# A change to a kernel

A Trainium2 kernel in raw Bass. Each change is traced through the code before it is run; then its result is given, and at the end why.

## The inputs

The reference program's inputs, by name, type and shape:

~~~text
L0_attn_Z_in: float32 [4, 256, 256]
L0_attn_A_l: float32 [32, 32]
L0_attn_r_l: float32 [1]
L0_attn_B_l: float32 [32, 32]
L0_attn_C_l: float32 [32, 32]
L0_ffn_rn_pre1: float32 [256]
L0_ffn_rn_pre2: float32 [256]
L0_ffn_rn_post1: float32 [256]
L0_ffn_rn_post2: float32 [256]
L0_ffn_rn_post: float32 [256]
L0_ffn_w_gate: float32 [256, 1024]
L0_ffn_w_up: float32 [256, 1024]
L0_ffn_w_down: float32 [1024, 256]
L0_ffn_router_w: float32 [256, 8]
L0_ffn_router_scale: float32 [256]
L0_ffn_per_expert_scale: float32 [8]
L0_ffn_we_gate: float32 [8, 256, 128]
L0_ffn_we_up: float32 [8, 256, 128]
L0_ffn_we_down: float32 [8, 128, 256]
L1_attn_w_dkv: float32 [128, 256]
L1_attn_w_q: float32 [256, 256]
L1_attn_w_uk: float32 [256, 128]
L1_attn_w_uv: float32 [256, 128]
L1_attn_w_o: float32 [256, 256]
L1_ffn_wg: float32 [256, 8]
L1_ffn_w1: float32 [8, 128, 256]
L1_ffn_w2: float32 [8, 256, 128]
~~~

## The kernel

This version passes the check below. Parts that the changes do not touch are left out, as marked.

~~~python
from collections import namedtuple
from contextlib import ExitStack
import concourse.bass as bass
from concourse import mybir
F32 = mybir.dt.float32
F32R = mybir.dt.float32r
U32 = mybir.dt.uint32
ALU = mybir.AluOpType
ACT = mybir.ActivationFunctionType
AX = mybir.AxisListType
P = 128
D = 256
TOKENS = 1024
TILES = TOKENS // P
BT = 4
BLK = BT * P
KC = D // P
E = 8
J0 = 8
U0 = J0 + E
U1 = E
LN_EPS = 1e-5
RMS_EPS = 1e-6
ROOT = float(D) ** -0.5
SA = 32
HEADS = 16
HD = D // HEADS
SLOT = 32
SEQ = 256
LAG = 2
STAGES = ["ffn0", "attn0", "ffn0", "ffn1", "attn1", "ffn1"]
WA = 2 * D + 2 * P + D + D + 2 * D
W_Q, W_C, W_K, W_V, W_O = 0, 2 * D, 3 * D, 4 * D, 5 * D
ROWS = 3 * HD
STEP = 64
Stage = namedtuple("Stage", "s kind p k before after d0 d1")
FAR = 3.0e38
NA = 3
N_SETUP = 6
def program(nc, x_in, w0, w1, wr, pre, posts, att0, r0, ident_in, cap_in, iota_in, wa, sel_in, bias_in, out,
            stages=STAGES):
    with ExitStack() as ctx:
        def sb(name, shape, dt=F32):
            return ctx.enter_context(nc.sbuf_tensor(name, shape, dt))
        def sem(name):
            return ctx.enter_context(nc.semaphore(name))
        ps = ctx.enter_context(nc.psum_tensor("ps", [P, 8, 512], F32))
# ... lines 48 to 53 left out
        NST = 2
        stage = sb("stage", [P, NST, 3 * D])
        stage1 = stage
        wr_raw = sb("wr_raw", [P, 2, KC, E])
        wr_h = sb("wr_h", [P, 2, KC, P], F32R)
        wr_l = sb("wr_l", [P, 2, KC, P], F32R)
        pre_c = sb("pre_c", [P, 3, KC])
        post_b = sb("post_b", [P, 3 * D + E])
        ident = sb("ident", [P, P])
        cap_c = sb("cap_c", [P, 1])
        iota_b = sb("iota_b", [P, BT * E])
        gel = sb("gel", [P, 2, BLK])
        act32 = sb("act32", [P, 2, BLK])
        ah = sb("ah", [P, NA, BLK], F32R)
        al = sb("al", [P, NA, BLK], F32R)
        macc = sb("macc", [P, BT, D])
        comb = sb("comb", [P, BT, D])
        tmp = sb("tmp", [P, BT, D])
        sq = sb("sq", [P, BT, D], mybir.dt.bfloat16)
        bn = sb("bn", [P, BT, 6])
        mv = sb("mv", [P, BT, 2])
        zs = sb("zs", [P, BT])
        zs_e = sb("zs_e", [P, BT])
        half = sb("half", [P, BT])
        ssq = sb("ssq", [P, 3, BT])
        ssq_e = sb("ssq_e", [P, 3, BT])
        rinv = sb("rinv", [P, 3, BT])
        small = sb("small", [SA, BLK])
        lgt = small[0:E, :]
        pxs = small[:, :].rearrange("p (s d) -> p s d", s=2)
        lg = sb("lg", [P, BT, E])
        mx = sb("mx", [P, BT, 8])
        mi = sb("mi", [P, BT, 8], U32)
        mif = sb("mif", [P, BT, 8])
        lsh = sb("lsh", [P, BT, E])
        lex = sb("lex", [P, BT, E])
        eq = sb("eq", [P, BT, E, 4])
        selm = sb("selm", [P, BT, E])
        em = sb("em", [P, BT, E])
        esum = sb("esum", [P, BT])
        erec = sb("erec", [P, BT])
        gs = sb("gs", [P, BT, E])
        gs1 = sb("gs1", [P, BT, E])
        aff = sb("aff", [P, 2, BT, E])
        a0 = sb("a0", [SA, 3 * SA])
        r0c = sb("r0c", [P, 1])
        m0 = sb("m0", [P, 2, P])
        pt = sb("pt", [SA, SA])
        macc1 = gel[:, :, :].rearrange("p s (t d) -> p (s t) d", d=D)
        mt = gel[:, :, :].rearrange("p s (c d) -> p s c d", c=2)
        att = act32[:, :, :].rearrange("p s (c d) -> p s c d", c=2)
        with ExitStack() as first:
            def sb0(name, shape, dt=F32R):
                return first.enter_context(nc.sbuf_tensor(name, shape, dt))
            w0u_h = sb0("w0u_h", [P, U0, KC, 2, P])
            w0u_l = sb0("w0u_l", [P, U0, KC, 2, P])
            w0d_h = sb0("w0d_h", [P, U0, D])
            w0d_l = sb0("w0d_l", [P, U0, D])
        wa_h = sb("wa_h", [P, WA], F32R)
        wa_l = sb("wa_l", [P, WA], F32R)
        sel = sb("sel", [P, 4, 4, P], F32R)
        bias = sb("bias", [P, 3 * P])
        ch = sb("ch", [P, BLK], F32R)
        cl = sb("cl", [P, BLK], F32R)
        qh = sb("qh", [P, 2, BLK], F32R)
        ql = sb("ql", [P, 2, BLK], F32R)
        kh, kl = ah, al
        qs = sb("qs", [P, HEADS // 2, BLK], F32R)
        ks = sb("ks", [P, HEADS // 2, BLK], F32R)
        va = sb("va", [P, BT, HEADS, SLOT])
        pb = sb("pb", [P, 3, 3 * P])
        pbt = sb("pbt", [P, 2, 4, 3 * P])
        wa_raw = va[:, :, :, :].rearrange("p t h s -> p (t h s)")[:, 0:WA]
        sel_raw = pbt[:, :, :, :].rearrange("p g j q -> p (g j q)")[:, 0:16 * P]
        ot = [b[:, :, :].rearrange("p s (g q) -> p (s g) q", q=SEQ) for b in (gel, act32)]
        on = comb[:, 0:2, :]
        oth = sb("oth", [P, 2, KC, P], F32R)
        otl = sb("otl", [P, 2, KC, P], F32R)
        mark = sb("mark", [P, 1])
        nmin = sb("nmin", [P, 4, 2])
        rec = sb("rec", [P, 2, HEADS])
        x_in_s = [sem(f"x_loaded{b}") for b in range(2)]
        ident_s = sem("ident_loaded")
        pre_s = sem("pre_weights_loaded")
        const_s = sem("consts_loaded")
        stage_s = [sem(f"stage_loaded{i}") for i in range(NST)]
        out_s = sem("out_stored")
        setup_pool = sem("setup_pool")
        wr_split = sem("router_split")
        w_hi = sem("weights_hi")
        w_lo = sem("weights_lo")
        bn_s = sem("ln_stats")
        mv_s = sem("ln_mean_var")
        zse_s = sem("ln_var_eps")
        zs_s = sem("ln_scale")
        z_s = sem("z_ready")
        zt_s = sem("zt_ready")
        zh_s = sem("zh_ready")
        zl_s = sem("zl_ready")
        gu_s = sem("gate_up_ready")
        gelu_s = sem("gelu_ready")
        prod_s = sem("prod_ready")
        ah_s = sem("act_hi_ready")
        al_s = sem("act_lo_ready")
        down_s = sem("down_ready")
        acc_s = sem("moe_accumulated")
        h1_s = sem("hidden1_ready")
        ah1_s = sem("hidden1_hi_ready")
        al1_s = sem("hidden1_lo_ready")
        down1_s = sem("down1_ready")
        lgt_ps_s = sem("logits_t_in_psum")
        lgt_s = sem("logits_t_ready")
        lg_ps_s = sem("logits_in_psum")
        tk = sem("topk_steps")
        lsh_s = sem("logits_shifted")
        lex_s = sem("logits_exp")
        dsq_s = sem("dense_squares")
        msq_s = sem("moe_squares")
        csq_s = sem("sum_squares")
        rms_e_s = sem("rms_eps_added")
        rd_s = sem("dense_rms_ready")
        rm_s = sem("moe_rms_ready")
        rc_s = sem("sum_rms_ready")
        dn_s = sem("dense_normed")
        mn_s = sem("moe_normed")
        comb_s = sem("sum_ready")
        fin_s = sem("ffn_out_ready")
        x_s = [sem(f"x_done{b}") for b in range(2)]
        a0_set = sem("attn0_setup")
        pt_ps_s = sem("attn0_bc_in_psum")
        mt_ps_s = sem("attn0_mt_in_psum")
        mt_s = sem("attn0_mt")
        px_s = sem("attn0_px")
        sc_ps_s = sem("attn0_scores_in_psum")
        att_s = sem("attn0_relu")
        attz_s = sem("attn0_corner")
        xz_s = sem("attn0_xz")
        o0_s = sem("attn0_out_in_psum")
        upd_s = sem("attn0_updated")
# ... lines 193 to 213 left out
        exp_s = sem("probs_ready")
        t_ps = sem("probs_t_in_psum")
        ptd_s = sem("probs_t_by_dve")
        pta_s = sem("probs_t_by_act")
        pv_ps = sem("pv_in_psum")
        ot_s = sem("out_t_ready")
        ob_ps = sem("out_back_in_psum")
        rec_s = sem("softmax_reciprocal")
# ... lines 222 to 240 left out
        def zt_count(p):
            return sum(1 for st in plan if st.kind != "attn0" for b in range(2) if st.p + b <= p)
        def units(st, b, kind):
            return {"ffn0": U0, "ffn1": U1}[kind] * ({"ffn0": st.d0, "ffn1": st.d1}[kind] + b * (st.kind == kind))
        def before(st, b):
            return st.kind if b else st.before
        blocks_before_attn1 = [st.d1 for st in plan if st.kind == "attn1"][0] if "attn1" in stages else 0
        def prepare_at(st, b):
            return 5 if b == 0 else 4
        last_ffn0 = max(st.s for st in plan if st.kind == "ffn0")
        WL = 4
        TK = 11
        by_act = (1, 3)
        def copied(hd):
            mine = [j for j in range(4) if (j in by_act) == (hd % 4 in by_act)]
            return pta_s if hd % 4 in by_act else ptd_s, len(mine) * (hd // 4) + mine.index(hd % 4) + 1
        def turn_bank(hd):
            return (3, 4, 6)[hd % 3]
        def out_bank(n, t):
            return 5 if t and n % 2 else 7
        @block.sync
        def _(sp):
            def load_x(b):
                sp.dma_start(x[:, BT * b:BT * (b + 1), :],
                             x_in[BLK * b:BLK * (b + 1), :].rearrange("(t p) d -> p t d", p=P)).then_inc(x_in_s[b], 16)
# ... lines 266 to 285 left out
        def _(pool):
# ... lines 287 to 307 left out
            def rms(i, squares, ready, fb, mul, add):
                pool.wait_ge(squares, fb + 1)
                nc.gpsimd.tensor_scalar(ssq_e[:, i, :], ssq[:, i, :], mul, add, ALU.mult, ALU.add).then_inc(rms_e_s, 1)
                state["rms"] += 1
                pool.wait_ge(rms_e_s, state["rms"])
                nc.gpsimd.tensor_tensor(rinv[:, i, :], ssq_e[:, i, :], half[:, :], ALU.pow).then_inc(ready, 1)
            def moe_rms(fb):
                rms(1, msq_s, rm_s, fb, 1.0 / D, RMS_EPS)
            def sum_rms(fb):
                rms(2, csq_s, rc_s, fb, 4.0 / D, 4.0 * RMS_EPS)
# ... lines 318 to 340 left out
            for st in plan:
                for b in range(2):
# ... lines 343 to 346 left out
                    if st.kind == "ffn0":
                        rms(0, dsq_s, rd_s, st.k + b, 1.0 / D, RMS_EPS)
                    if st.kind == "ffn0" and not (b and st.after == "ffn1"):
                        moe_rms(st.k + b)
                        sum_rms(st.k + b)
# ... lines 352 to 357 left out
        def _(pe):
            def split3(o, lh, ll, rh, rl, start, stop, **kw):
                pe.matmul(o, lh, rh, start=start, stop=False, **kw)
                pe.matmul(o, ll, rh, start=False, stop=False, **kw)
                return pe.matmul(o, lh, rl, start=False, stop=stop, **kw)
            def transposes(p):
                pe.wait_ge(z_s, p + 1)
                if p == 0:
                    pe.wait_ge(ident_s, 16)
                for kc in range(KC):
                    for t in range(BT):
                        mm = pe.transpose(ps[:, kc, t * P:(t + 1) * P], z2[:, p % 2, t, kc * P:(kc + 1) * P],
                                          ident[:, :])
                mm.then_inc(zt_s, 1)
            def logits_t(which, bank, first):
                if first:
                    pe.wait_ge(wr_split, 1)
                for kc in range(KC):
                    mm = split3(ps[:, bank, :], wr_h[:, which, kc, :], wr_l[:, which, kc, :],
                                zh[:, kc, :], zl[:, kc, :], kc == 0, kc == KC - 1)
                mm.then_inc(lgt_ps_s, 1)
            def logits(bank, n):
                pe.wait_ge(lgt_s, n + 1)
                for t in range(BT):
                    mm = pe.transpose(ps[:, bank, t * E:(t + 1) * E], lgt[:, t * P:(t + 1) * P], ident[0:E, 0:E])
                mm.then_inc(lg_ps_s, 1)
            def left_downs(st, b):
                if before(st, b) == "ffn0":
                    for i in (LAG, 1):
                        down0(units(st, b, "ffn0") - i)
                if before(st, b) == "ffn1":
                    for i in (LAG, 1):
                        down1(units(st, b, "ffn1") - i)
            def block_start(st, b):
                if before(st, b) == "ffn0":
                    pe.wait_ge(prod_s, units(st, b, "ffn0") - 1)
                if before(st, b) == "ffn1":
                    pe.wait_ge(ah1_s, units(st, b, "ffn1"))
                if before(st, b) != "attn1":
                    transposes(st.p + b)
                left_downs(st, b)
            def split_ready(p):
                pe.wait_ge(zh_s, zt_count(p))
                pe.wait_ge(zl_s, zt_count(p))
# ... lines 402 to 452 left out
            def ffn1(st):
                k = st.k
                for b in range(2):
                    for c in range(U1):
                        n, fb = U1 * (k + b) + c, k + b
                        last_out = before(st, b) == "attn1"
                        if c == 0:
# ... lines 460 to 466 left out
                            if fb:
                                pe.wait_ge(tk, TK * routed["ffn1", fb - 1] + 1)
                            logits_t(1, 3, not f0)
                            if last_out:
                                out_turn(3, 0)
# ... lines 472 to 478 left out
                        if n >= 3:
                            pe.wait_ge(ah1_s, n - 2)
                        for kc in range(KC):
                            mm = split3(ps[:, n % 3, :], w1_h[:, c, kc * P:(kc + 1) * P], w1_l[:, c, kc * P:(kc + 1) * P],
                                        zh[:, kc, :], zl[:, kc, :], kc == 0, kc == KC - 1)
                        mm.then_inc(h1_s, 1)
                        if c == 1:
                            logits(3, routed["ffn1", fb])
                        if c >= LAG:
                            down1(n - LAG)
            def down1(n):
                c, slot = n % U1, (U0 * f0 + n) % NA
                pe.wait_ge(al1_s, n + 1)
                if f0 or n >= 2:
                    pe.wait_ge(acc_s, E * f0 + n - 1)
                if "attn1" in stages and n == U1 * 2:
                    pe.wait_ge(yt_s, 8)
                for t in range(BT):
                    mm = split3(ps[:, 6 - 2 * (n % 2) + t // 2, (t % 2) * D:(t % 2 + 1) * D],
                                ah[:, slot, t * P:(t + 1) * P], al[:, slot, t * P:(t + 1) * P],
                                w1_h[:, c, D:], w1_l[:, c, D:], True, True)
                mm.then_inc(down1_s, 1)
            def attn1(st):
                p = st.p
                for b in range(2):
                    block_start(st, b)
                    if b:
                        out_back(1, 0)
                        out_back(1, 1)
                    pe.wait_ge(wal_s, WL)
                    pe.wait_ge(sel_s, 1)
                    split_ready(p + b)
                    for m in range(2):
                        for kc in range(KC):
                            w = W_Q + kc * D + m * P
                            mm = split3(ps[:, 2 + m, :], wa_h[:, w:w + P], wa_l[:, w:w + P], zh[:, kc, :], zl[:, kc, :],
                                        kc == 0, kc == KC - 1)
                        mm.then_inc(q_ps, 1)
                        if b:
                            for t in range(2):
                                (out_project if m else out_turn)(1, t)
                    for kc in range(KC):
                        w = W_C + kc * P
                        mm = split3(ps[:, 0, :], wa_h[:, w:w + P], wa_l[:, w:w + P], zh[:, kc, :], zl[:, kc, :],
                                    kc == 0, kc == KC - 1)
                    mm.then_inc(c_ps, 1)
                    for s in range(4):
                        stack(b, s)
                    pe.wait_ge(ch_s, b + 1)
                    pe.wait_ge(cl_s, b + 1)
                    if b:
                        pe.wait_ge(yt_s, 4)
                    for m in range(2):
                        w = W_K + m * P
                        split3(ps[:, 5 + m, :], wa_h[:, w:w + P], wa_l[:, w:w + P], ch[:, :], cl[:, :], True, True)\
                            .then_inc(k_ps, 1)
                    for t in range(BT):
                        mm = split3(ps[:, 7 * (1 - t // 2), (t % 2) * D:(t % 2 + 1) * D], ch[:, t * P:(t + 1) * P],
                                    cl[:, t * P:(t + 1) * P], wa_h[:, W_V:W_V + D], wa_l[:, W_V:W_V + D], True, True)
                    mm.then_inc(v_ps, 1)
                    for s in range(4, HEADS):
                        stack(b, s)
                    pe.wait_ge(sta_s, 8 * (b + 1))
                    pe.wait_ge(std_s, 8 * (b + 1))
                    pe.wait_ge(v_s, b + 1)
                    for hb in range(2 * HEADS):
                        hd = 2 * HEADS * b + hb
                        scores(hd)
                        if hb >= 2:
                            probs_turn(hd - 2)
                        if hb % 4 == 3 and hb >= 7:
                            pv(hd // 4 - 1)
                        for i, (at, step) in enumerate(zip((5, 7, 10, 12, 14), 2 * (out_back, out_turn, out_project))):
                            if hb == HEADS + at:
                                step(2 * b, i // 3)
                    probs_turn(2 * HEADS * (b + 1) - 2)
                    probs_turn(2 * HEADS * (b + 1) - 1)
                    out_project(2 * b, 1)
                    if b == 0 or st.after:
                        transposes(p + b + 1)
                    pv(8 * (b + 1) - 1)
                if st.after != "ffn1":
                    for step in (out_back, out_turn, out_project):
                        step(3, 0)
                        step(3, 1)
            def stack(b, s):
                half, i = divmod(s, HEADS // 2)
                m, pair = divmod(i, 4)
                if half == 0:
                    pe.wait_ge(qh_s, 2 * b + m + 1)
                    pe.wait_ge(ql_s, 2 * b + m + 1)
                else:
                    pe.wait_ge(kh_s, 2 * b + m + 1)
                    pe.wait_ge(kl_s, 2 * b + m + 1)
                if s == 2:
                    pe.wait_ge(ql_s, 2 * b + 2)
                if s == 3 and b == 0:
                    pe.wait_ge(acc_s, E * f0 + U1 * blocks_before_attn1)
                if s >= 4:
                    done = (HEADS * b + s - 4) // 2 + 1
                    pe.wait_ge(std_s if s % 2 else sta_s, done)
                hi, lo = (qh, ql) if half == 0 else (kh, kl)
                pe.matmul(ps[:, 1 + s % 4, :], sel[:, 2 * half, pair, :], hi[:, m, :], start=True, stop=False)
                pe.matmul(ps[:, 1 + s % 4, :], sel[:, 2 * half + 1, pair, :], lo[:, m, :], start=False, stop=True)\
                  .then_inc(st_ps, 1)
            def scores(hd):
                t0, h = (hd // HEADS % 2) * SEQ, hd % HEADS
                r0, r1 = STEP * (h % 2), STEP * (h % 2) + ROWS
                if hd >= 3:
                    pe.wait_ge(exp_s, hd - 2)
                pe.matmul(ps[:, hd % 3, 0:P], qs[r0:r1, h // 2, t0:t0 + P], ks[r0:r1, h // 2, t0:t0 + P],
                          start=True, stop=True)
                pe.matmul(ps[:, hd % 3, P:3 * P], qs[r0:r1, h // 2, t0 + P:t0 + 2 * P],
                          ks[r0:r1, h // 2, t0:t0 + 2 * P], start=True, stop=True).then_inc(s_ps, 1)
            def probs_turn(hd):
                pe.wait_ge(exp_s, hd + 1)
                if hd >= 3:
                    pe.wait_ge(*copied(hd - 3))
                for c in range(3):
                    mm = pe.transpose(ps[:, turn_bank(hd), c * P:(c + 1) * P], pb[:, hd % 3, c * P:(c + 1) * P],
                                      ident[:, :])
                mm.then_inc(t_ps, 1)
            def pv(g):
                n, gi = divmod(g, 4)
                for j in (2, 3):
                    pe.wait_ge(*copied(4 * g + j))
                if g >= 2:
                    pe.wait_ge(ot_s, g - 1)
                for c in range(2):
                    for j in range(4):
                        o = ps[SLOT * j:SLOT * (j + 1), 5, g % 2 * SEQ + c * P:(g % 2 + 1) * SEQ]
                        mm = pe.matmul(o, va[:, 2 * (n % 2) + c, 4 * gi + j, :],
                                       pbt[:, g % 2, j, c * SEQ:SEQ + c * P], start=c == 0, stop=c == 1,
                                       skip_group_check=True, tile_position=(0, SLOT * j))
                mm.then_inc(pv_ps, 1)
            def out_back(n, t):
                pe.wait_ge(ot_s, 4 * (n + 1))
                if n:
                    pe.wait_ge(yt_s, 2 * n + t * (1 - n % 2))
                elif t:
                    pe.wait_ge(yt_s, 1)
                else:
                    pe.wait_ge(v_s, 1)
                for g in range(4):
                    mm = pe.transpose(ps[:, out_bank(n, t), g * P:(g + 1) * P], ot[n % 2][:, g, t * P:(t + 1) * P],
                                      ident[:, :])
                mm.then_inc(ob_ps, 1)
            def out_turn(n, t):
                pe.wait_ge(on_s, 2 * n + t + 1)
                for kc in range(KC):
                    mm = pe.transpose(ps[:, out_bank(n, t), kc * P:(kc + 1) * P], on[:, t, kc * P:(kc + 1) * P],
                                      ident[:, :])
                mm.then_inc(o2_ps, 1)
            def out_project(n, t):
                pe.wait_ge(oth_s, 2 * n + t + 1)
                pe.wait_ge(otl_s, 2 * n + t + 1)
                for kc in range(KC):
                    w = W_O + kc * D
                    mm = split3(ps[:, out_bank(n, t), 0:D], oth[:, t, kc, :], otl[:, t, kc, :],
                                wa_h[:, w:w + D], wa_l[:, w:w + D], kc == 0, kc == KC - 1)
                mm.then_inc(y_ps, 1)
            def attn0(st):
                p, k = st.p, st.k
                left_downs(st, 0)
                pe.wait_ge(prod_s, U0 * st.d0)
                for b in range(2):
                    z = z2[:, (p + b) % 2, :, :]
                    pe.wait_ge(z_s, p + b + 1)
                    pe.wait_ge(a0_set, 3)
                    if b:
                        pe.wait_ge(mt_s, k + 2)
                        pe.wait_ge(px_s, k + 2)
                    for i in range(2):
                        for c in range(2):
                            for t in range(2):
                                pe.matmul(ps[:, i, c * D + t * P:c * D + (t + 1) * P],
                                          z[:, 2 * i + t, c * P:(c + 1) * P], m0[:, t, :], start=True, stop=True)
                        pe.matmul(ps[0:SA, 2 + i, 0:D], pt[:, :], z[0:SA, 2 * i, :], start=True, stop=True)\
                          .then_inc(mt_ps_s, 1)
                    if b:
                        pe.wait_ge(att_s, k + 2)
                    else:
                        pe.wait_ge(acc_s, E * st.d0)
                    for i in range(2):
                        pe.wait_ge(px_s, k + 2 * b + i + 1)
                        for c in range(2):
                            mm = pe.matmul(ps[:, 4 + i, c * D:(c + 1) * D], z[0:SA, 2 * i, c * P:(c + 1) * P],
                                           pxs[:, i, :], start=True, stop=True)
                        mm.then_inc(sc_ps_s, 1)
                    if b:
                        pe.wait_ge(x_s[0], st.s + 1)
                        if st.after:
                            pe.wait_ge(mt_s, k + 4)
                            transposes(p + 2)
                    for i in range(2):
                        pe.wait_ge(mt_s, k + 2 * b + i + 1)
# ... lines 675 to 689 left out
        def _(act):
            def weights_hi(u):
                act.wait_ge(stage_s[u % NST], 16 * (u // NST + 1))
                raw = stage[:, u % NST, :]
                if u < U0:
                    if u == 0:
                        act.wait_ge(pre_s, 16)
                    for kc in range(KC):
                        nc.scalar.activation(w0u_h[:, u, kc, :, :], raw[:, kc * D:(kc + 1) * D], ACT.Copy,
                                             scale=pre_c[:, int(u >= J0), kc:kc + 1])
                    nc.scalar.activation(w0d_h[:, u, :], raw[:, 2 * D:3 * D], ACT.Copy).then_inc(w_hi, 1)
                else:
                    nc.scalar.activation(w1_h[:, u - U0, :], raw[:, 0:2 * D], ACT.Copy).then_inc(w_hi, 1)
            def z_hi(p):
                act.wait_ge(zt_s, zt_count(p))
                for kc in range(KC):
                    a = nc.scalar.activation(zh[:, kc, :], ps[:, kc, :], ACT.Copy)
                a.then_inc(zh_s, 1)
            def squares(i, src, wait, before, done, fb):
                act.wait_ge(*wait)
                if before[1]:
                    act.wait_ge(*before)
                for t in range(BT):
                    a = nc.scalar.activation(sq[:, t, :], src(t), ACT.Square, accum_out=ssq[:, i, t:t + 1])
                a.then_inc(done, 1)
            def logits_t_out(n, bank):
                act.wait_ge(lgt_ps_s, n + 1)
                nc.scalar.activation(lgt, ps[0:E, bank, :], ACT.Copy).then_inc(lgt_s, 1)
            def exps(n):
                act.wait_ge(lsh_s, n + 1)
                nc.scalar.activation(lex[:, :, :], lsh[:, :, :], ACT.Exp).then_inc(lex_s, 1)
            def gelu(n):
                act.wait_ge(gu_s, n + 1)
                if n >= 2:
                    act.wait_ge(prod_s, n - 1)
                nc.scalar.activation(gel[:, n % 2, :], ps[:, 2 * (n % 2), :], ACT.Gelu_apprx_tanh).then_inc(gelu_s, 1)
            def act_hi(n):
                act.wait_ge(prod_s, n + 1)
                if n >= NA:
                    act.wait_ge(down_s, n - NA + 1)
                nc.scalar.activation(ah[:, n % NA, :], act32[:, n % 2, :], ACT.Copy).then_inc(ah_s, 1)
            def moe_squares(fb):
                squares(1, lambda t: macc[:, t, :], (acc_s, E * (fb + 1)), (dsq_s, fb + 1), msq_s, fb)
            def sum_squares(fb):
                squares(2, lambda t: comb[:, t, :], (comb_s, fb + 1), (msq_s, fb + 1), csq_s, fb)
            def left_hi(st, b):
                if before(st, b) == "ffn0":
                    act_hi(units(st, b, "ffn0") - 1)
# ... lines 738 to 761 left out
                            exps(routed["ffn0", fb])
                        if c == J0 + 1:
                            squares(0, lambda t: ps[:, 4 + t // 2, (t % 2) * D:(t % 2 + 1) * D],
                                    (down_s, U0 * fb + J0), (csq_s, fb), dsq_s, fb)
                if st.after is None:
                    act_hi(U0 * (k + 2) - 1)
                    moe_squares(k + 1)
                    sum_squares(k + 1)
            def ffn1(st):
                p, k = st.p, st.k
                for b in range(2):
                    for c in range(U1):
                        n, fb = U1 * (k + b) + c, k + b
                        if c == 0:
                            left_hi(st, b)
                            if before(st, b) != "attn1":
                                z_hi(p + b)
                            if before(st, b) == "attn1":
                                out_hi(3, 0)
                                out_hi(3, 1)
                            logits_t_out(routed["ffn1", fb], 3)
                        act.wait_ge(h1_s, n + 1)
                        if n >= NA:
                            act.wait_ge(down1_s, n - NA + 1)
                        if n >= 2:
                            act.wait_ge(al1_s, n - 1)
                        elif n == 0 and f0:
                            act.wait_ge(al_s, U0 * f0)
                        if c == 0 and before(st, b) == "attn1":
                            act.wait_ge(ob_ps, 8)
                        nc.scalar.activation(act32[:, n % 2, :], ps[:, n % 3, :], ACT.Relu)
                        nc.scalar.activation(ah[:, (U0 * f0 + n) % NA, :], ps[:, n % 3, :], ACT.Relu).then_inc(ah1_s, 1)
                        if c == 2:
                            exps(routed["ffn1", fb])
                        if before(st, b) == "ffn0" and c == 1:
                            moe_squares(f0 - 1)
                        if before(st, b) == "ffn0" and c == 4:
                            sum_squares(f0 - 1)
                        if fb == 1 and c == 2 and "attn1" in stages:
                            act.wait_ge(wa_s, 16)
                            nc.scalar.activation(wa_h[:, :], wa_raw, ACT.Copy).then_inc(wah_s, 1)
                        if fb == 1 and c == 4 and "attn1" in stages:
                            act.wait_ge(sel_in_s, 32)
                            nc.scalar.activation(sel[:, :, :, :].rearrange("p a b c -> p (a b c)"), sel_raw,
                                                 ACT.Copy).then_inc(sel_s, 1)
            def attn1(st):
                p = st.p
                for b in range(2):
                    if b == 0:
                        z_hi(p)
                    for m in range(2):
                        act.wait_ge(q_ps, 2 * b + m + 1)
                        nc.scalar.activation(qh[:, m, :], ps[:, 2 + m, :], ACT.Copy, scale=-(HD ** -0.5))\
                          .then_inc(qh_s, 1)
                        if b and m == 0:
                            out_hi(1, 0)
                            out_hi(1, 1)
                    act.wait_ge(c_ps, b + 1)
                    nc.scalar.activation(ch[:, :], ps[:, 0, :], ACT.Copy).then_inc(ch_s, 1)
                    for m in range(2):
                        act.wait_ge(k_ps, 2 * b + m + 1)
                        nc.scalar.activation(kh[:, m, :], ps[:, 5 + m, :], ACT.Copy).then_inc(kh_s, 1)
                    for s in range(0, HEADS, 2):
                        act.wait_ge(st_ps, HEADS * b + s + 1)
                        dst = (qs if s < HEADS // 2 else ks)[:, s % (HEADS // 2), :]
                        nc.scalar.activation(dst, ps[:, 1 + s % 4, :], ACT.Copy).then_inc(sta_s, 1)
                    for hb in range(2 * HEADS):
                        hd = 2 * HEADS * b + hb
                        if hb == HEADS + 8:
                            out_hi(2 * b, 0)
                        if hb == HEADS + 15:
                            out_hi(2 * b, 1)
                        act.wait_ge(sm_s, hd + 1)
                        if hd >= 3:
                            act.wait_ge(t_ps, hd - 2)
                        nc.scalar.activation(pb[:, hd % 3, 0:P], ps[:, hd % 3, 0:P], ACT.Exp,
                                             bias=nmin[:, hd % 4, 0:1], scale=-1.0)
                        nc.scalar.activation(pb[:, hd % 3, P:3 * P], ps[:, hd % 3, P:3 * P], ACT.Exp,
                                             bias=nmin[:, hd % 4, 1:2], scale=-1.0).then_inc(exp_s, 1)
                        if hb >= 3 and (hd - 3) % 4 in by_act:
                            probs_t(hd - 3)
                        if hb % 4 == 0 and hb >= 8:
                            out_t(hd // 4 - 2)
                    out_t(8 * (b + 1) - 2)
                    for i in (3, 2, 1):
                        if (4 - i) in by_act:
                            probs_t(2 * HEADS * (b + 1) - i)
                    if b == 0 or st.after:
                        z_hi(p + b + 1)
                    out_t(8 * (b + 1) - 1)
                if st.after != "ffn1":
                    out_hi(3, 0)
                    out_hi(3, 1)
            def probs_t(hd):
                act.wait_ge(t_ps, hd + 1)
                if hd >= 8:
                    act.wait_ge(pv_ps, hd // 4 - 1)
                nc.scalar.activation(pbt[:, hd // 4 % 2, hd % 4, :], ps[:, turn_bank(hd), 0:3 * P], ACT.Copy)\
                  .then_inc(pta_s, 1)
            def out_t(g):
                act.wait_ge(pv_ps, g + 1)
                if g >= 8:
                    act.wait_ge(ob_ps, 2 * (g // 4 - 1))
                nc.scalar.activation(ot[g // 4 % 2][:, g % 4, :], ps[:, 5, g % 2 * SEQ:(g % 2 + 1) * SEQ], ACT.Copy).then_inc(ot_s, 1)
            def out_hi(n, t):
                act.wait_ge(o2_ps, 2 * n + t + 1)
                nc.scalar.activation(oth[:, t, :, :].rearrange("p c q -> p (c q)"), ps[:, out_bank(n, t), 0:D], ACT.Copy)\
                  .then_inc(oth_s, 1)
            def attn0(st):
                k = st.k
                left_hi(st, 0)
                moe_squares(st.d0 - 1)
                for b in range(2):
                    for i in range(2):
                        n = k + 2 * b + i
                        act.wait_ge(mt_ps_s, n + 1)
                        if b:
                            act.wait_ge(o0_s, n - 1)
                        elif i == 0:
                            act.wait_ge(prod_s, U0 * st.d0)
                        nc.scalar.activation(mt[:, i, :, :], ps[:, i, :], ACT.Copy).then_inc(mt_s, 1)
                    for i in range(2):
                        n = k + 2 * b + i
                        act.wait_ge(sc_ps_s, n + 1)
                        if n == k:
                            act.wait_ge(al_s, U0 * st.d0)
                        nc.scalar.activation(att[:, i, :, :], ps[:, 4 + i, :], ACT.Relu).then_inc(att_s, 1)
                    if b == 0:
                        sum_squares(st.d0 - 1)
                if st.after:
                    z_hi(st.p + 2)
            act.dma_start(pre_c[:, :, :], pre).then_inc(pre_s, 16)
            act.dma_start(ident[:, :], ident_in).then_inc(ident_s, 16)
            act.dma_start(wr_raw[:, :, :, :], wr).then_inc(const_s, 16)
            act.dma_start(a0[:, :], att0).then_inc(const_s, 16)
            act.dma_start(r0c[:, :], r0.partition_broadcast(P)).then_inc(const_s, 16)
            act.dma_start(cap_c[:, :], cap_in).then_inc(const_s, 16)
            act.dma_start(iota_b[:, :], iota_in.partition_broadcast(P)).then_inc(const_s, 16)
            act.dma_start(post_b[:, :], posts.partition_broadcast(P)).then_inc(const_s, 16)
            if "ffn0" in stages:
                weights_hi(0)
            for st in plan:
                {"ffn0": ffn0, "ffn1": ffn1, "attn0": attn0, "attn1": attn1}[st.kind](st)
        @block.vector
        def _(dve):
            steps = {"tk": 0}
            step = sem("setup_dve")
            V = nc.vector
            def weights_lo(u):
                dve.wait_ge(w_hi, u + 1)
                raw = stage[:, u % NST, :]
                if u < U0:
                    for kc in range(KC):
                        V.scalar_tensor_tensor(w0u_l[:, u, kc, :, :].rearrange("p g m -> p (g m)"), raw[:, kc * D:(kc + 1) * D],
                                               pre_c[:, int(u >= J0), kc:kc + 1],
                                               w0u_h[:, u, kc, :, :].rearrange("p g m -> p (g m)").bitcast(F32),
                                               ALU.mult, ALU.subtract)
                    V.tensor_tensor(w0d_l[:, u, :], raw[:, 2 * D:3 * D], w0d_h[:, u, :].bitcast(F32),
# ... lines 920 to 964 left out
            def z_lo(p):
                dve.wait_ge(zh_s, zt_count(p))
                for kc in range(KC):
                    i = V.tensor_tensor(zl[:, kc, :], ps[:, kc, :], zh[:, kc, :].bitcast(F32), ALU.subtract)
                i.then_inc(zl_s, 1)
            def tstep(i):
                i.then_inc(tk, 1)
                steps["tk"] += 1
            def tdone():
                dve.wait_ge(tk, steps["tk"])
# ... lines 975 to 1033 left out
            def acc0(n):
                fb, c = divmod(n, U0)
                if c < J0:
                    return
                e = c - J0
                if e == 0 and fb:
                    dve.wait_ge(mn_s, fb)
                accumulate(macc, down_s, n + 1, E * fb + e, e, 6 if e % 2 == 0 else 4, fb % 2,
                           TK * (routed["ffn0", fb] + 1))
            def product(n):
                dve.wait_ge(gelu_s, n + 1)
                if n >= 2:
                    dve.wait_ge(ah_s, n - 1)
                    dve.wait_ge(al_s, n - 1)
                V.tensor_tensor(act32[:, n % 2, :], gel[:, n % 2, :], ps[:, 2 * (n % 2) + 1, :], ALU.mult)\
                 .then_inc(prod_s, 1)
            def act_lo(n):
                dve.wait_ge(ah_s, n + 1)
                if n >= NA:
                    dve.wait_ge(down_s, n - NA + 1)
                V.tensor_tensor(al[:, n % NA, :], act32[:, n % 2, :], ah[:, n % NA, :].bitcast(F32), ALU.subtract)\
                 .then_inc(al_s, 1)
            def dense_norm(fb):
                dve.wait_ge(rd_s, fb + 1)
                if fb:
                    dve.wait_ge(fin_s, fb)
                for t in range(BT):
                    i = V.scalar_tensor_tensor(comb[:, t, :], ps[:, 4 + t // 2, (t % 2) * D:(t % 2 + 1) * D],
                                               rinv[:, 0, t:t + 1], post_b[:, 0:D], ALU.mult, ALU.mult)
                i.then_inc(dn_s, 1)
            def moe_norm(fb):
                dve.wait_ge(rm_s, fb + 1)
                dve.wait_ge(dn_s, fb + 1)
                if fb:
                    dve.wait_ge(x_s[(fb - 1) % 2], x_count(fb - 1))
                for t in range(BT):
                    i = V.scalar_tensor_tensor(tmp[:, t, :], macc[:, t, :], rinv[:, 1, t:t + 1],
                                               post_b[:, D:2 * D], ALU.mult, ALU.mult)
                i.then_inc(mn_s, 1)
                dve.wait_ge(mn_s, fb + 1)
                V.tensor_tensor(comb[:, :, :], comb[:, :, :], tmp[:, :, :], ALU.add).then_inc(comb_s, 1)
            def finish0(fb, b):
                dve.wait_ge(rc_s, fb + 1)
                dve.wait_ge(comb_s, fb + 1)
                for t in range(BT):
                    i = V.scalar_tensor_tensor(tmp[:, t, :], comb[:, t, :], rinv[:, 2, t:t + 1],
                                               post_b[:, 2 * D:3 * D], ALU.mult, ALU.mult)
                i.then_inc(fin_s, 1)
                dve.wait_ge(fin_s, fb + 1)
                xb = x[:, BT * b:BT * (b + 1), :]
                V.tensor_tensor(xb, xb, tmp[:, :, :], ALU.add).then_inc(x_s[b], 1)
            def x_count(fb):
                return [st.s for st in plan if st.kind == "ffn0" and st.k == fb // 2 * 2][0] + 1
            def left_lo(st, b):
                left_acc(st, b, 3)
                if before(st, b) == "ffn0":
                    act_lo(units(st, b, "ffn0") - 1)
            def left_acc(st, b, i):
                if before(st, b) == "ffn0":
                    acc0(units(st, b, "ffn0") - i)
                if before(st, b) == "ffn1":
                    acc1(units(st, b, "ffn1") - i)
            def prepare(p, part):
                if p < norms:
                    (normalise if part else ln_stats)(p)
# ... lines 1099 to 1171 left out
                            finish0(f0 - 1, 1)
                        first = prepare_at(st, b)
                        if c == first or c == first + 1:
                            prepare(p + b + 1, c - first)
                if st.after is None:
                    for i in (3, 2, 1):
                        acc1(U1 * (k + 2) - i)
            def stage_of(fb):
                return [st.s for st in plan if st.kind == "ffn1" and st.k == fb // 2 * 2][0]
            def acc1(n):
                fb, e = divmod(n, U1)
                b = fb % 2
                if e == 0 and fb:
                    dve.wait_ge(x_s[1 - b], stage_of(fb - 1) + 1)
                elif e == 0 and f0:
                    dve.wait_ge(prod_s, U0 * f0)
                if e == 0 and fb == 2 and "attn1" in stages:
                    dve.wait_ge(ob_ps, 6)
                accumulate(macc1, down1_s, n + 1, E * f0 + n, e, 6 - 2 * (n % 2), b, TK * (routed["ffn1", fb] + 1))
                if e == E - 1:
                    dve.wait_ge(acc_s, E * f0 + n + 1)
                    xb = x[:, BT * b:BT * (b + 1), :]
                    V.scalar_tensor_tensor(xb, macc1[:, :, :], 0.5, xb, ALU.mult, ALU.add).then_inc(x_s[b], 1)
            def attn1(st):
                p = st.p
                for b in range(2):
                    left_acc(st, b, 3)
                    z_lo(p + b)
                    if b:
                        out_norm(1, 0)
                        out_norm(1, 1)
                    for m in range(2):
                        dve.wait_ge(qh_s, 2 * b + m + 1)
                        V.scalar_tensor_tensor(ql[:, m, :], ps[:, 2 + m, :], -(HD ** -0.5), qh[:, m, :].bitcast(F32),
                                               ALU.mult, ALU.subtract).then_inc(ql_s, 1)
                        if b:
                            for t in range(2):
                                if m:
                                    out_add(p, 1, t)
                                else:
                                    out_lo(1, t)
                        else:
                            left_acc(st, b, 2 - m)
                    dve.wait_ge(ch_s, b + 1)
                    V.tensor_tensor(cl[:, :], ps[:, 0, :], ch[:, :].bitcast(F32), ALU.subtract).then_inc(cl_s, 1)
                    for s in (1, 3):
                        stack_out(b, s)
                    for m in range(2):
                        dve.wait_ge(kh_s, 2 * b + m + 1)
                        V.tensor_tensor(kl[:, m, :], ps[:, 5 + m, :], kh[:, m, :].bitcast(F32), ALU.subtract)\
                         .then_inc(kl_s, 1)
                    dve.wait_ge(v_ps, b + 1)
                    dve.wait_ge(wal_s, WL + 2)
                    for t in range(BT):
                        v = ps[:, 7 * (1 - t // 2), (t % 2) * D:(t % 2 + 1) * D].rearrange("p (h d) -> p h d", d=HD)
                        i = V.tensor_copy(va[:, t, :, 0:HD], v)
                    i.then_inc(v_s, 1)
                    for s in range(5, HEADS, 2):
                        stack_out(b, s)
                    for hb in range(2 * HEADS):
                        hd = 2 * HEADS * b + hb
                        if hb in (HEADS + 6, HEADS + 13):
                            out_norm(2 * b, hb // (HEADS + 13))
                        if hb == HEADS + 9:
                            out_lo(2 * b, 0)
                        if hb == HEADS + 11:
                            out_add(p, 2 * b, 0)
                        bias_min(hd)
                        if hb >= 3 and (hd - 3) % 4 not in by_act:
                            probs_t(hd - 3)
                        if hb == 6 or hb == 10:
                            prepare(p + b + 1, hb // 8)
                    for i in (3, 2, 1):
                        if (4 - i) not in by_act:
                            probs_t(2 * HEADS * (b + 1) - i)
                    out_lo(2 * b, 1)
                    out_add(p, 2 * b, 1)
                if st.after != "ffn1":
                    for t in range(2):
                        out_norm(3, t)
                    for t in range(2):
                        out_lo(3, t)
                    for t in range(2):
                        out_add(p, 3, t)
            def stack_out(b, s):
                dve.wait_ge(st_ps, HEADS * b + s + 1)
                V.tensor_copy((qs if s < HEADS // 2 else ks)[:, s % (HEADS // 2), :], ps[:, 1 + s % 4, :])\
                 .then_inc(std_s, 1)
            def bias_min(hd):
                dve.wait_ge(s_ps, hd + 1)
                if hd >= 4:
                    dve.wait_ge(exp_s, hd - 3)
                if hd == 0:
                    dve.wait_ge(sel_in_s, 32)
                for c, (lo, hi) in enumerate(((0, P), (P, 3 * P))):
                    s = ps[:, hd % 3, lo:hi]
                    i = V.tensor_tensor_reduce(s, s, bias[:, lo:hi], 1.0, FAR, ALU.add, ALU.min,
                                               nmin[:, hd % 4, c:c + 1])
                i.then_inc(sm_s, 1)
            def probs_t(hd):
                dve.wait_ge(t_ps, hd + 1)
                if hd >= 8:
                    dve.wait_ge(pv_ps, hd // 4 - 1)
                V.tensor_copy(pbt[:, hd // 4 % 2, hd % 4, :], ps[:, turn_bank(hd), 0:3 * P]).then_inc(ptd_s, 1)
            def out_norm(n, t):
                c = 2 * n + t + 1
                dve.wait_ge(ob_ps, c)
                if c > 2:
                    dve.wait_ge(o2_ps, c - 2)
                o = ps[:, out_bank(n, t), :].rearrange("p (h s) -> p h s", s=SLOT)
                V.reciprocal(rec[:, t, :], o[:, :, HD]).then_inc(rec_s, 1)
                dve.wait_ge(rec_s, c)
                V.tensor_tensor(on[:, t, :].rearrange("p (h d) -> p h d", d=HD), o[:, :, 0:HD],
                                rec[:, t, :].rearrange("p (h o) -> p h o", o=1).broadcast_to([P, HEADS, HD]),
                                ALU.mult).then_inc(on_s, 1)
            def out_lo(n, t):
                dve.wait_ge(oth_s, 2 * n + t + 1)
                V.tensor_tensor(otl[:, t, :, :].rearrange("p c q -> p (c q)"), ps[:, out_bank(n, t), 0:D],
                                oth[:, t, :, :].rearrange("p c q -> p (c q)").bitcast(F32), ALU.subtract)\
                 .then_inc(otl_s, 1)
            def out_add(p, n, t):
                c = 2 * n + t + 1
                dve.wait_ge(y_ps, c)
                xt = x[:, 2 * n + t, :]
                V.tensor_tensor(xt, xt, ps[:, out_bank(n, t), 0:D], ALU.add).then_inc(yt_s, 1)
                if t == 1 and n % 2:
                    dve.wait_ge(yt_s, c)
                    V.memset(mark[:, :], 0.0).then_inc(x_s[n // 2], 1)
            def attn0_setup():
                dve.wait_ge(const_s, 16 * N_SETUP)
                for t in range(2):
                    i = V.tensor_scalar(m0[:, t, :], ident[:, :], r0c[:, 0:1], None, ALU.mult)
                i.then_inc(a0_set, 1)
                dve.wait_ge(a0_set, 1)
                V.tensor_copy(m0[0:SA, 0, 0:SA], a0[:, 0:SA]).then_inc(a0_set, 1)
                dve.wait_ge(pt_ps_s, 1)
                V.tensor_copy(pt[:, :], ps[0:SA, 7, 0:SA]).then_inc(a0_set, 1)
            def attn0(st):
                p, k = st.p, st.k
                left_lo(st, 0)
                left_acc(st, 0, 2)
                left_acc(st, 0, 1)
                for b in range(2):
# ... lines 1315 to 1343 left out
                    if b == 0:
                        prepare(p + 2, 0)
                        prepare(p + 2, 1)
            if "ffn0" not in stages:
                router_weights()
            prepare(0, 0)
# ... lines 1350 to 1354 left out
def kernel(**inputs):
# ... lines 1356 to 1387 left out
    arrays = {
        "x": a["L0_attn_Z_in"].reshape(TOKENS, D), "w0": w0, "w1": w1, "wr": wr, "pre": pre, "posts": posts,
        "att0": att0, "r0": a["L0_attn_r_l"], "ident": np.eye(P, dtype=np.float32), "cap": cap,
        "iota": np.tile(np.arange(E, dtype=np.float32), BT), "wa": wa, "sel": sel, "bias": bias,
# ... lines 1392 to 1394 left out
    args = [nc.dram_tensor(f"in_{k}_dram", v.shape, mybir.dt.from_np(v.dtype), kind="ExternalInput").ap()
            for k, v in arrays.items()]
    out = nc.dram_tensor("out_dram", (TOKENS, D), F32, kind="ExternalOutput").ap()
# ... lines 1398 to 1401 left out
~~~

## The check

Each version is built for the chip and then run in the instruction-level simulator with its race detector on. The run must end, and the outputs must be finite and agree with the reference within bounds. A version can fail by a data race, a semaphore race, a deadlock, NaN or inf, wrong values, a read of memory that it has not written, or a refusal by the build. The simulator fills memory that was never written with NaN and refuses most reads of bytes that still belong to an earlier tile.

## Change 1, to the kernel above

~~~diff
--- before.py
+++ after.py
@@ -121,7 +121,7 @@
         qs = sb("qs", [P, HEADS // 2, BLK], F32R)
         ks = sb("ks", [P, HEADS // 2, BLK], F32R)
         va = sb("va", [P, BT, HEADS, SLOT])
-        pb = sb("pb", [P, 3, 3 * P])
+        pb = sb("pb", [P, 4, 3 * P])
         pbt = sb("pbt", [P, 2, 4, 3 * P])
         wa_raw = va[:, :, :, :].rearrange("p t h s -> p (t h s)")[:, 0:WA]
         sel_raw = pbt[:, :, :, :].rearrange("p g j q -> p (g j q)")[:, 0:16 * P]
@@ -544,18 +544,19 @@
                     for hb in range(2 * HEADS):
                         hd = 2 * HEADS * b + hb
                         scores(hd)
-                        if hb >= 2:
-                            probs_turn(hd - 2)
-                        if hb % 4 == 3 and hb >= 7:
-                            pv(hd // 4 - 1)
+                        if hb >= 3:
+                            probs_turn(hd - 3)
+                        if hb % 4 == 0 and hb >= 8:
+                            pv(hd // 4 - 2)
                         for i, (at, step) in enumerate(zip((5, 7, 10, 12, 14), 2 * (out_back, out_turn, out_project))):
                             if hb == HEADS + at:
                                 step(2 * b, i // 3)
-                    probs_turn(2 * HEADS * (b + 1) - 2)
-                    probs_turn(2 * HEADS * (b + 1) - 1)
+                    for i in (3, 2, 1):
+                        probs_turn(2 * HEADS * (b + 1) - i)
                     out_project(2 * b, 1)
                     if b == 0 or st.after:
                         transposes(p + b + 1)
+                    pv(8 * (b + 1) - 2)
                     pv(8 * (b + 1) - 1)
                 if st.after != "ffn1":
                     for step in (out_back, out_turn, out_project):
@@ -595,7 +596,7 @@
                 if hd >= 3:
                     pe.wait_ge(*copied(hd - 3))
                 for c in range(3):
-                    mm = pe.transpose(ps[:, turn_bank(hd), c * P:(c + 1) * P], pb[:, hd % 3, c * P:(c + 1) * P],
+                    mm = pe.transpose(ps[:, turn_bank(hd), c * P:(c + 1) * P], pb[:, hd % 4, c * P:(c + 1) * P],
                                       ident[:, :])
                 mm.then_inc(t_ps, 1)
             def pv(g):
@@ -832,22 +833,22 @@
                         if hb == HEADS + 15:
                             out_hi(2 * b, 1)
                         act.wait_ge(sm_s, hd + 1)
-                        if hd >= 3:
-                            act.wait_ge(t_ps, hd - 2)
-                        nc.scalar.activation(pb[:, hd % 3, 0:P], ps[:, hd % 3, 0:P], ACT.Exp,
+                        if hd >= 4:
+                            act.wait_ge(t_ps, hd - 3)
+                        nc.scalar.activation(pb[:, hd % 4, 0:P], ps[:, hd % 3, 0:P], ACT.Exp,
                                              bias=nmin[:, hd % 4, 0:1], scale=-1.0)
-                        nc.scalar.activation(pb[:, hd % 3, P:3 * P], ps[:, hd % 3, P:3 * P], ACT.Exp,
+                        nc.scalar.activation(pb[:, hd % 4, P:3 * P], ps[:, hd % 3, P:3 * P], ACT.Exp,
                                              bias=nmin[:, hd % 4, 1:2], scale=-1.0).then_inc(exp_s, 1)
-                        if hb >= 3 and (hd - 3) % 4 in by_act:
-                            probs_t(hd - 3)
+                        if hb >= 4 and hd % 4 in by_act:
+                            probs_t(hd - 4)
                         if hb % 4 == 0 and hb >= 8:
                             out_t(hd // 4 - 2)
-                    out_t(8 * (b + 1) - 2)
-                    for i in (3, 2, 1):
+                    for i in (4, 3, 2, 1):
                         if (4 - i) in by_act:
                             probs_t(2 * HEADS * (b + 1) - i)
                     if b == 0 or st.after:
                         z_hi(p + b + 1)
+                    out_t(8 * (b + 1) - 2)
                     out_t(8 * (b + 1) - 1)
                 if st.after != "ffn1":
                     out_hi(3, 0)
@@ -1237,11 +1238,11 @@
                         if hb == HEADS + 11:
                             out_add(p, 2 * b, 0)
                         bias_min(hd)
-                        if hb >= 3 and (hd - 3) % 4 not in by_act:
-                            probs_t(hd - 3)
+                        if hb >= 4 and hd % 4 not in by_act:
+                            probs_t(hd - 4)
                         if hb == 6 or hb == 10:
                             prepare(p + b + 1, hb // 8)
-                    for i in (3, 2, 1):
+                    for i in (4, 3, 2, 1):
                         if (4 - i) not in by_act:
                             probs_t(2 * HEADS * (b + 1) - i)
                     out_lo(2 * b, 1)
~~~

### Trace

1. Hunks in order.
 - `pb` grows from `[P, 3, 3*P]` to `[P, 4, 3*P]`: 1536 more bytes per partition.
 - PE loop of `attn1`: `probs_turn(hd - 3)` from hb 3, and `pv(hd // 4 - 2)` at hb 8, 12, ..., 28. The tail has three turns, then `out_project`, `transposes`, `pv(6)`, `pv(7)` (for b=0). Banks 3, 4, 6 (turns), 5 (pv), 0 and 1 (transposes).
 - `probs_turn` reads `pb[:, hd % 4]`.
 - ACT: the wait on `t_ps` becomes `hd - 3` from hd 4, exps write `pb` slot `hd % 4`, and `probs_t(hd - 4)` is used. The tail is `probs_t` over (4,3,2,1), then `z_hi`, then both `out_t` calls.
 - DVE: `probs_t(hd - 4)`, with tail (4,3,2,1).

2. Does `pb` still fit? Space is tight, so add it in bytes per partition.
 - The scoped w0 tensors take 2·32768 + 2·16384 = 98304.
 - What replaces them: wa 14336, sel 8192, bias 1536, ch/cl 4096, qh/ql 8192, qs/ks 32768, va 8192, pb 6144, pbt 12288, oth/otl 4096, mark/nmin/rec 164. The sum is 100004.
 - Printed persistent tensors: stage 6144, router 4224, pre/post 3128, ident/cap/iota 644, gel/act32 8192, ah/al 12288, macc/comb/tmp 12288, sq 2048, statistics 320, small 2048, top-k group 2080, attn0 group 1540. The sum is 54944.
 - The six omitted lines fit x, z2, zh, zl, w1_h, w1_l, which by their uses take 8192·3 + 32768 = 57344.
 - The total is 212292 against about 208 KiB (about 212,800). About 500 bytes remain, and rounding the tiny tensors to 32 bytes costs about 220. It fits, if the omitted lines are as inferred and the roughly 208 KiB holds.

3. Does the shift of `pbt` disturb the early `sel_raw` load? `pbt` moves from 81920..94208 to 83456..95744 in the reused region. Both ranges lie inside the old `w0d_l` (81920..98304), so the old owner is the same. The load's own wait is in left-out lines.

4. Are `pb` slots reused safely? exp(hd) writes slot `hd % 4`, last read by probs_turn(hd-4), whose increment makes `t_ps` hd-3. The wait is `act.wait_ge(t_ps, hd - 3)`. For hd=4 it is t_ps>=1; for hd=32 it is t_ps>=29. The read side waits `exp_s, hd + 1`. Closed, across the block boundary too.

5. Score banks: scores(hd) writes bank hd%3 after `exp_s >= hd-2`, meaning exp(hd-3) is done. This is unchanged. `nmin` slots have their own unchanged waits.

6. Turn banks: probs_turn(h) reuses the bank of h-3 and waits `copied(h-3)`. First trips: PE at hb=3 does turn(0), and at hb=6 turn(3) needs copied(0), made by DVE at hd=4. That needs only scores(4) and turn(0). At hb=28, turn(25) needs copied(22), made by DVE at hd=26. In the tail turn(31) needs copied(28), the DVE tail's i=4, which needs t_ps 29 (PE hb=31) and pv_ps 6 (pv(5), PE hb=28). No cycle.

7. Parity of the copies: hd%4 equals (hd-4)%4, so `hd % 4 in by_act` selects the right owner. In the tail i=4,3,2,1 are heads 28..31 with 4-i = 0..3. ACT takes 29 and 31, DVE 28 and 30. Each is copied once, and `copied` counts agree.

8. The pv sequence: hb=8 gives pv(0), hb=12 gives pv(1), hb=28 gives pv(5), then 6 and 7. For b=1, hd=40 gives 10-2=8, hd=60 gives 13, and the tail gives 14 and 15. None is missing or doubled. pv(0) at hb=8 waits copied(2), by DVE at hd=6, and copied(3), by ACT at hd=7. `pbt` slot reuse: probs_t(8) at hd=12 waits pv_ps>=1, given at PE hb=8. Fine.

9. Out-projection steps inside the loop. out_back(0,0) at PE hb=21 needs ot_s 4, which is out_t(3) at ACT hb=20. That needs pv(3) at PE hb=20, which needs copied(15) by ACT at hd=19. DVE out_norm at hb=22 needs PE hb=21. out_back(0,1) at PE hb=28 stands behind pv(5), which needs copied(23) by ACT at hd=27; DVE out_norm at hb=29 comes later. out_hi at ACT hb=31 needs out_turn at PE hb=30, which needs exp_s 28 at most and copied(24) from DVE hb=28. No cycle.

10. Tail progress: ACT does probs_t(29), probs_t(31), z_hi, out_t(6), out_t(7). PE does turns, out_project, transposes, pv(6), pv(7). z_hi needs the transposes, which come before pv(6). pv(7) needs ot_s>=6, which is out_t(5) from ACT hb=28. It ends. Transposes write banks 0 and 1, whose last readers exp(30) and exp(31) precede turn(31)'s `exp_s` 32.

11. Bank 5 is shared by two halves: pv(g) writes columns `g % 2 * SEQ`, and out_t(g-1) reads the other half. `pe.wait_ge(ot_s, g - 1)` orders only out_t(g-2). What orders out_t(g-1)'s read against pv(g)'s write? In the loop out_t(g-1) is at ACT hb=4g+4, while pv(g) waits copied(4g+3), made by ACT at hb=4g+7. The Trainium skill's PSUM page says ScalarE's queue is strict FIFO, and copied(4g+3)'s increment comes from a later ACT instruction than out_t(g-1). For g=6: out_t(5) at 28, copied(27) at 31. Ordered.

12. Now g=7. Before the change `out_t(8 * (b + 1) - 2)` stood ahead of the tail's probs_t on ACT, so copied(31) implied out_t(6) had passed. After it, out_t(6) follows probs_t(31) and z_hi. pv(7)'s waits are copied(30), copied(31), and ot_s>=6, which counts only out_t(0..5). Nothing makes PE wait for out_t(6). After pv(6) raises pv_ps to 7, PE goes straight to pv(7), writing bank 5 columns 256..511 on all four quadrants, while ACT's out_t(6) may read bank 5 columns 0..255 on all partitions. In the other direction, out_t(6) waits pv_ps>=7 only, not 8. The pair is unordered both ways. z_hi delays the ACT read but is no edge.

13. Do disjoint columns excuse it? The skill's "PSUM — Partial Sum Buffer" states that a TensorE write and a ScalarE read in the same bank and quadrant collide even at disjoint columns. So this is a bank conflict. It occurs at b=0 (pv(7) against out_t(6)) and b=1 (pv(15) against out_t(14)). The printed bank uses elsewhere in attn1 keep engines apart: turns take three whole banks, and odd `out_back` uses 5 and 7.

14. Next block: out_back(1,1) in bank 5 waits ot_s 8. Q projection into banks 2 and 3 follows pv(7)'s copied(30) and copied(31). Nothing further breaks. Element-wise values are right.

15. Weighing: heads, slots and waits close without deadlock, and space closes narrowly. The one fault is bank 5 at the tail, where moving out_t(6) behind probs_t(31) removed the implied order before pv(7). The forecast is a race reported as a PSUM bank conflict. The doubt is whether the detector judges by bank or by bytes.

Verdict before the run: it fails with a data race (chance of passing: 32 in 100).

### Result

The version failed with a data race.

~~~text
PsumBankConflict: PSUM bank conflict (core 0): Activation READ(ps) and the earlier PE WRITE(ps) both use PSUM bank 5, partitions 0-31, and nothing orders them: the earlier instruction is PE instruction #2306 and engine Activation is only synchronized with PE instructions through #2301.
Prior Instruction I-3202 :  PE Matmult out=[dt.float32@ps_set+2944:[[4096, 32], [1, 128]]] in=[dt.float32@pbt_set+1792:[[3072, 128], [1, 128]], dt.float32@va_set+1920:[[2048, 128], [1, 32]]] start_tensor_calc=False stop_tensor_calc=True tile_size=(128, 32) tile_position=(0, 0) 
Current Instruction I-5059 : ACT Activation wait:S[pv_in_psum]>=7 out=[dt.float32@act32_set+512:[[1024, 128], [1, 256]]] in=[dt.float32@ps_set+2560:[[4096, 128], [1, 256]], 0, 1, 0] func=ActivationFunctionType.Copy  update:S[out_t_ready]++1
~~~

## Trying a fix

Step 12 found it, and step 13 the bank rule: PE #2306 at `ps` 2944 is `pv(7)`, the Activation read at 2560 is `out_t(6)` under `pv_in_psum>=7`, and PE order ends at #2301, `pv(6)`. `pv(g)` must count `out_t(g - 1)`; both tails, `pv(7)` and `pv(15)`, need it.

~~~diff
--- before.py
+++ after.py
@@ -604,6 +604,6 @@
                 for j in (2, 3):
                     pe.wait_ge(*copied(4 * g + j))
-                if g >= 2:
-                    pe.wait_ge(ot_s, g - 1)
+                if g >= 1:
+                    pe.wait_ge(ot_s, g)
                 for c in range(2):
                     for j in range(4):
~~~

`pv(7)` now waits for `ot_s` 7, so the read in `out_t(6)` precedes every write; `pv(15)` waits for 15 likewise. The new risk is a cycle. `out_t(6)` needs `z_hi` and `pv(6)`, both fed by PE work ahead of `pv(7)`. In the loop `out_t(g - 1)` already precedes the copy that `pv(g)` awaits. Space is unchanged. What remains is a fault in left-out lines or in the later block that this one hid. Chance of passing: 90 in 100.

The patched version passed the check.

The run confirms that `pe.wait_ge(ot_s, g)` orders the named pair and brings no deadlock; the patched version was not run on a chip. It cures the fault. In the loop the added count was already implied. At the tail it gives up the overlap of `pv(7)` with `z_hi` and `out_t(6)`. By the code, moving `out_t(8 * (b + 1) - 2)` back ahead of the tail's `probs_t` would restore the order too, through `copied(31)`; that was not run.

## Why change 1 failed

The deciding rule, from the skill's "PSUM — Partial Sum Buffer", is that two engines must be ordered per bank and quadrant, even at disjoint columns. Before the change `out_t(6)` stood ahead of the tail's ACT copies, so the in-order queue protected it. A chip could be harmed: that page reports an error status and wrong data for readers when the accesses coincide. Chip: not run.

The trace in hindsight. Step 12 decided it, and step 11 gave the right reason for the loop trips. The message settles the doubt in step 15, since the columns are disjoint and the bank is what it names.

Recounted: 100004, 54944 and 57344 bytes give 212292, about 500 below about 212,800.

Step 2 rested on inferred shapes for left-out lines. The b=1 pair in step 13, `pv(15)` with `out_t(14)`, follows from the same code but is not named by the message. The patched version covers it with `ot_s` 15.

To carry over. When a delayed pipeline moves a PSUM read behind the copies that the next matmul waits for, recount which reads of the shared bank and quadrant the matmul's waits still imply, in the loop's tail as well as its middle, even where the columns are disjoint.
